# A change to a kernel

A Trainium2 kernel in raw Bass. Each change is traced through the code before it is run; then its result is given, and at the end why.

## The inputs

The reference program's inputs, by name, type and shape:

~~~text
x: float32 [16, 64, 256]
ctx_2048: float32 [16, 64, 256]
mask_BxSxS2_ff0: float32 [16, 64, 64]
g_xattn: float32 [2]
g_ffn: float32 [2]
L0_xattn_Wq: float32 [256, 256]
L0_xattn_bq: float32 [256]
L0_xattn_Wk: float32 [256, 256]
L0_xattn_bk: float32 [256]
L0_xattn_Wv: float32 [256, 256]
L0_xattn_bv: float32 [256]
L0_ffn_w_gate: float32 [1024, 256]
L0_ffn_w_up: float32 [1024, 256]
L0_ffn_w_down: float32 [256, 1024]
L0_ffn_ln_weight: float32 [1024]
L1_xattn_ln_w: float32 [256]
L1_xattn_ln_b: float32 [256]
L1_xattn_wq: float32 [2048, 256]
L1_xattn_wq_scale: float32 []
L1_xattn_q_in_scale: float32 [256]
L1_xattn_wqx: float32 [2048, 256]
L1_xattn_wqx_scale: float32 []
L1_xattn_qx_in_scale: float32 [256]
L1_xattn_wk: float32 [1024, 256]
L1_xattn_wk_scale: float32 []
L1_xattn_k_in_scale: float32 [256]
L1_xattn_wv: float32 [1024, 256]
L1_xattn_wv_scale: float32 []
L1_xattn_v_in_scale: float32 [256]
L1_xattn_w_kv_x: float32 [2048, 256]
L1_xattn_qln_w: float32 [128]
L1_xattn_qln_b: float32 [128]
L1_xattn_kln_w: float32 [128]
L1_xattn_kln_b: float32 [128]
L1_xattn_qxln_w: float32 [128]
L1_xattn_qxln_b: float32 [128]
L1_xattn_kxln_w: float32 [128]
L1_xattn_kxln_b: float32 [128]
L1_xattn_wproj: float32 [256, 4096]
L1_xattn_proj_w_scale: float32 []
L1_xattn_proj_in_scale: float32 []
L1_xattn_proj_smooth: float32 [4096]
L1_ffn_W1: float32 [7, 256, 256]
L1_ffn_Wg: float32 [7, 256, 256]
L1_ffn_W2: float32 [7, 256, 256]
L1_ffn_Ws1: float32 [256, 256]
L1_ffn_Wsg: float32 [256, 256]
L1_ffn_Ws2: float32 [256, 256]
L1_ffn_gate_w: float32 [256, 7]
L1_ffn_gate_b: float32 [7]
L1_ffn_biases: float32 [7]
~~~

## The kernel

This version passes the check below. Parts that the changes do not touch are left out, as marked.

~~~python
from contextlib import ExitStack, contextmanager
import concourse.bass as bass
from concourse import mybir
F32 = mybir.dt.float32
F32R = mybir.dt.float32r
BF16 = mybir.dt.bfloat16
U16 = mybir.dt.uint16
ALU = mybir.AluOpType
ACT = mybir.ActivationFunctionType
AX = mybir.AxisListType
P = 128
BATCH, SEQ, E = 16, 64, 256
TOK = BATCH * SEQ
TILES = TOK // P
# ... lines 15 to 18 left out
HEADS, KV, D = 16, 8, 128
EXPERTS, TOP_K = 7, 3
# ... lines 21 to 24 left out
LN_EPS, RMS_EPS, QUANT_EPS = 1e-5, 1e-6, 1e-5
# ... lines 26 to 38 left out
def flamingo_program(nc, t):
    ctx = ExitStack()
    with ctx:
        def sb(name, shape, dt=F32):
            return ctx.enter_context(nc.sbuf_tensor(name, shape, dt))
# ... lines 44 to 47 left out
            "half": sb("neg_half", [P, 32]),
# ... lines 49 to 53 left out
        with ExitStack() as right, ExitStack() as left:
# ... lines 55 to 62 left out
            k["wx"] = nc.dram_tensor("wx_parts", (3, 2, P, KT, Slots.CH), F32, kind="Internal").ap()
# ... lines 64 to 67 left out
class Slots:
    CH = 512
    COUNT = 9
    def __init__(self, nc, c):
        def each(name, n, shape):
            tensors = [c.enter_context(nc.sbuf_tensor(f"{name}{i}", shape, F32R)) for i in range(n)]
            return tensors, [nc.sbuf_base - (n - i) * KT * self.CH * 4 for i in range(n)]
        self.hi, self.hi_at = each("w_hi", self.COUNT, [P, KT, self.CH])
        self.lo, self.lo_at = each("w_lo", self.COUNT, [P, KT, self.CH])
        self.p_hi, self.p_hi_at = each("p_hi", 4, [P, 4, E])
        self.p_lo, self.p_lo_at = each("p_lo", 4, [P, 4, E])
class PassWeights:
    CH = 512
    def __init__(self, nc, c, k, slots, kinds, places, cross):
        self.nc, self.k, self.cross, self.kinds = nc, k, cross, kinds
        L = self.L = "x" if cross else "c"
        def sb(name, shape, dt=F32):
            return c.enter_context(nc.sbuf_tensor(f"{L}_{name}", shape, dt))
        self.smooth, self.ismooth = sb("smooth", [P, HEADS]), sb("ismooth", [P, HEADS])
        self.insc, self.wsc, self.sc = sb("insc", [P, 3, KT]), sb("wsc", [P, 3]), sb("sc", [P, 3, KT])
        self.lnp, self.pscale, self.coef = sb("lnp", [P, 4]), sb("pscale", [P, 2]), sb("coef", [P, 2])
        self.sums = sb("sums", [P, len(kinds), 8])
        self.hi, self.lo = [slots.hi[i] for i in places], [slots.lo[i] for i in places]
        self.raw = [nc.alloc_sbuf_tensor_at(f"{L}_raw{n}", [P, KT, self.CH], F32, offset=slots.lo_at[i]) for n, i in enumerate(places)]
    def semaphores(self, take):
        L = self.L
        self.small, self.scales = take(f"{L}_small"), take(f"{L}_scales")
        self.loaded = [take(f"{L}_loaded{i}") for i in range(len(self.kinds))]
        self.sum_done, self.mean_done, self.centred = take(f"{L}_wsum_done"), take(f"{L}_wmean_done"), take(f"{L}_centred")
        self.hi_done, self.lo_done = take(f"{L}_hi_done"), take(f"{L}_lo_done")
    def centred_count(self, n):
        return sum(kind in "qk" for kind, _ in self.kinds[:n + 1])
    def load_small(self, eng, t):
        x_ = "x" if self.cross else ""
        kinds = ("q",) if self.cross else ("q", "k", "v")
        small = [(self.insc[:, n, :], t[f"L1_{m}{x_}_in_scale"]) for n, m in enumerate(kinds)]
        small += [(self.wsc[:, n:n + 1], t[f"L1_w{m}{x_}_scale"].rearrange("(o n) -> o n", o=1).broadcast_to([P, 1])) for n, m in enumerate(kinds)]
        small += [(self.smooth[:], t["L1_smoothT"][:, HEADS * self.cross:HEADS * (self.cross + 1)])]
        small += [(self.lnp[:, n:n + 1], t[f"L1_{m}"].rearrange("(d o) -> d o", o=1))
# ... lines 107 to 110 left out
        for dst, src in small:
            eng.dma_start(dst, src).then_inc(self.small, 16)
    def load(self, sp, t, n):
        kind, i = self.kinds[n]
        source = {"q": "L1_wqxT" if self.cross else "L1_wqT", "k": "L1_wkT", "v": "L1_wvT"}[kind]
        sp.dma_start(self.raw[n][:], t[source][:, i * self.CH:(i + 1) * self.CH].rearrange("(c p) f -> p c f", p=P)).then_inc(self.loaded[n], 16)
    def scale(self, dve):
        V = self.nc.vector
        kinds = 1 if self.cross else 3
        dve.wait_ge(self.small, 16 * (2 * kinds + 7))
# ... lines 121 to 130 stand in the diff
        V.tensor_reduce(s, self.raw[n][:].rearrange("p c (h d) -> p (c h) d", d=D), AX.X, ALU.add).then_inc(self.sum_done, 1)
        dve.wait_ge(self.sum_done, self.centred_count(n))
        V.tensor_scalar(s, s, 1.0 / D, None, ALU.mult).then_inc(self.mean_done, 1)
    def centre(self, pool, n):
        pool.wait_ge(self.mean_done, self.centred_count(n))
        heads = self.raw[n][:].rearrange("p c (h d) -> p (c h) d", d=D)
        self.nc.gpsimd.tensor_tensor(heads, heads, bcast(self.sums[:, n, :], 2, D), ALU.subtract).then_inc(self.centred, 1)
    def high(self, act, n):
        kind = self.kinds[n][0]
        if kind in "qk":
# ... lines 141 to 147 stand in the diff
    def low(self, dve, n, earlier=False):
        if not earlier:
            dve.wait_ge(self.hi_done, n + 1)
        for c_ in range(KT):
            last = self.nc.vector.scalar_tensor_tensor(self.lo[n][:, c_, :], self.raw[n][:, c_, :], self.sc[:, "qkv".index(self.kinds[n][0]), c_:c_ + 1],
                                                       self.hi[n][:, c_, :].bitcast(F32), ALU.mult, ALU.subtract)
        last.then_inc(self.lo_done, 1)
class OutputWeights:
    CH = 512
# ... lines 157 to 162 left out
    def load(self, sp, t, i):
        at = self.first + i * self.CH
        sp.dma_start(self.raw[i][:], t["L1_wprojT"][at:at + self.CH, :].rearrange("(h d) f -> d h f", d=D)).then_inc(self.loaded[i], 16)
# ... lines 166 to 168 left out
    def low(self, pool, i):
        pool.wait_ge(self.hi_done, self.order.index(i) + 1)
        self.nc.gpsimd.tensor_tensor(self.lo[i], self.raw[i][:], self.hi[i].bitcast(F32), ALU.subtract).then_inc(self.lo_done, 1)
class Experts:
    NE, X, N = EXPERTS + 1, EXPERTS, ST * P
# ... lines 174 to 176 left out
    def __init__(self, nc, c, take, k, slots, qkT_at, banks, outputs):
        self.nc, self.k = nc, k
        def sb(name, shape, dt=F32):
            return c.enter_context(nc.sbuf_tensor("m_" + name, shape, dt))
        def over(name, shape, at, dt=F32):
            return nc.alloc_sbuf_tensor_at("m_" + name, shape, dt, offset=at)
        KB, N, X, NE = 1024, self.N, self.X, self.NE
# ... lines 184 to 193 left out
        self.gt, self.eq = over("gt", [P, ST, X * X], qkT_at + 8 * KB), over("eq", [P, ST, X * X], qkT_at + 9 * KB)
        self.h_hi = [over(f"h_hi{i}", [P, KT, N], at, F32R) for i, at in enumerate((slots.hi_at[0], slots.lo_at[0]))]
        self.h_lo = [over(f"h_lo{i}", [P, KT, N], at, F32R) for i, at in enumerate((slots.hi_at[1], slots.lo_at[1]))]
        self.gw, self.gb, self.eb, self.earlier = sb("gw", [P, KT, X]), sb("gb", [P, X]), sb("eb", [P, X]), sb("earlier", [P, X, X])
        self.lg, self.pr, self.bp, self.rank = (sb(n, [P, TILES, X]) for n in ("lg", "pr", "bp", "rank"))
        self.we, self.mx, self.sm = sb("we", [P, TILES, NE]), sb("mx", [P, TILES]), sb("sm", [P, TILES])
        self.stats, self.mv, self.ve, self.rs = sb("stats", [P, 2, 6]), sb("mv", [P, 2, 2]), sb("ve", [P, 2]), sb("rs", [P, 2])
        self.first, self.out = banks, outputs
        names = ("gates_loaded", "ones_made", "earlier_made", "w_hi_done", "w_lo_done", "stats_done", "mv_done", "ve_done", "rs_done", "normed",
                 "turned", "xnT_done", "xhi_done", "xlo_done", "logits_done", "lg_done", "mx_done", "sub_done", "exp_done", "sm_done", "rec_done",
# ... lines 204 to 212 left out
    def load_gates(self, sp, t):
        sp.dma_start(self.gw[:], t["L1_gate_w"].rearrange("(c p) x -> p c x", p=P)).then_inc(self.q["gates_loaded"], 16)
        for dst, src in ((self.gb, "L1_gate_b"), (self.eb, "L1_biases")):
            sp.dma_start(dst[:], t[src].rearrange("(o n) -> o n", o=1).broadcast_to([P, self.X])).then_inc(self.q["gates_loaded"], 16)
# ... lines 217 to 226 left out
    def make_earlier(self, pool):
        G, q = self.nc.gpsimd, self.q
        G.memset(self.earlier[:], 1.0).then_inc(q["ones_made"], 1)
        pool.wait_ge(q["ones_made"], 1)
        G.affine_select(out=self.earlier[:], in_=self.earlier[:], compare_op=ALU.is_gt, fill=0.0, base=0,
                        pattern=[[1, self.X], [-1, self.X]], channel_multiplier=0).then_inc(q["earlier_made"], 1)
# ... lines 233 to 243 left out
    def moments(self, dve, j):
        V, q, u = self.nc.vector, self.q, j % 2
        V.bn_stats(self.stats[:, u, :], self.k["x"][:, j, :]).then_inc(q["stats_done"], 1)
# ... lines 247 to 249 left out
        if j >= 2:
            dve.wait_ge(q["rs_done"], j - 1)
        V.tensor_scalar(self.ve[:, u:u + 1], self.mv[:, u, 1:2], 1.0, LN_EPS, ALU.mult, ALU.add).then_inc(q["ve_done"], 1)
    def rstd(self, pool, j):
        u = j % 2
        pool.wait_ge(self.q["ve_done"], j + 1)
        if j >= 2:
            pool.wait_ge(self.q["normed"], j - 1)
        self.nc.gpsimd.tensor_tensor(self.rs[:, u:u + 1], self.ve[:, u:u + 1], self.k["half"][:, 0:1], ALU.pow).then_inc(self.q["rs_done"], 1)
    def normalise(self, dve, j):
        u = j % 2
        dve.wait_ge(self.q["rs_done"], j + 1)
        if j >= 2:
            dve.wait_ge(self.q["turned"], j - 1)
        self.nc.vector.tensor_scalar(self.xn[:, u, :], self.k["x"][:, j, :], self.mv[:, u, 0:1], self.rs[:, u:u + 1],
                                     ALU.subtract, ALU.mult).then_inc(self.q["normed"], 1)
    def turn(self, pe, j, bank):
# ... lines 267 to 271 left out
        last.then_inc(self.q["turned"], 1)
    def keep(self, act, j, bank):
        act.wait_ge(self.q["turned"], j + 1)
# ... lines 275 to 277 left out
        turned = bank[:, 0:E].rearrange("p (c n) -> p c n", c=KT)
        self.nc.scalar.activation(self.xnT[:, j % 2], turned, ACT.Copy).then_inc(self.q["xnT_done"], 1)
        self.nc.scalar.activation(self.xT_hi[:, :, j * P:(j + 1) * P], turned, ACT.Copy).then_inc(self.q["xhi_done"], 1)
# ... lines 281 to 293 left out
    def keep_logits(self, dve, j, bank):
# ... lines 295 to 298 left out
        self.nc.vector.tensor_tensor(self.lg[:, j, :], bank[:, E:E + self.X], self.gb[:], ALU.add).then_inc(self.q["lg_done"], 1)
    def less_max(self, dve, s):
        V, q, r = self.nc.vector, self.q, slice(s * ST, (s + 1) * ST)
        dve.wait_ge(q["lg_done"], (s + 1) * ST)
        V.tensor_reduce(self.mx[:, r], self.lg[:, r, :], AX.X, ALU.max).then_inc(q["mx_done"], 1)
        dve.wait_ge(q["mx_done"], s + 1)
        V.tensor_tensor(self.lg[:, r, :], self.lg[:, r, :], bcast(self.mx[:, r], 2, self.X), ALU.subtract).then_inc(q["sub_done"], 1)
# ... lines 306 to 309 left out
    def route(self, dve, s):
        V, q, X, r = self.nc.vector, self.q, self.X, slice(s * ST, (s + 1) * ST)
        lg, pr, bp, rank, sm, gt, eq = self.lg[:, r, :], self.pr[:, r, :], self.bp[:, r, :], self.rank[:, r, :], self.sm[:, r], self.gt, self.eq
        dve.wait_ge(q["exp_done"], s + 1)
        V.tensor_reduce(sm, lg, AX.X, ALU.add).then_inc(q["sm_done"], 1)
# ... lines 315 to 317 left out
        V.tensor_tensor(pr, lg, bcast(sm, 2, X), ALU.mult).then_inc(q["pr_done"], 1)
        dve.wait_ge(q["pr_done"], s + 1)
        V.tensor_tensor(bp, pr, bcast(self.eb[:], 1, ST), ALU.add).then_inc(q["bp_done"], 1)
        dve.wait_ge(q["bp_done"], s + 1)
        other, own = bcast(bp, 2, X), bcast(bp, 3, X)
        V.tensor_tensor(gt[:].rearrange("p j (e o) -> p j e o", o=X), other, own, ALU.is_gt).then_inc(q["gt_done"], 1)
        V.tensor_tensor(eq[:].rearrange("p j (e o) -> p j e o", o=X), other, own, ALU.is_equal).then_inc(q["eq_done"], 1)
# ... lines 325 to 330 left out
        V.tensor_tensor(gt[:], gt[:], eq[:], ALU.add).then_inc(q["sum_done"], 1)
        dve.wait_ge(q["sum_done"], s + 1)
        V.tensor_reduce(rank.rearrange("p j x -> p (j x)"), gt[:].rearrange("p j (e o) -> p (j e) o", o=X), AX.X, ALU.add).then_inc(q["rank_done"], 1)
# ... lines 334 to 336 left out
        V.tensor_reduce(sm, rank, AX.X, ALU.add).then_inc(q["ws_done"], 1)
# ... lines 338 to 343 left out
        V.tensor_tensor(self.we[:, r, 1:self.NE], rank, bcast(sm, 2, X), ALU.mult).then_inc(q["we_done"], 1)
# ... lines 345 to 404 left out
    def add(self, dve, n):
        e, s = self.UNITS[n]
        for j in range(ST):
# ... lines 408 to 411 left out
            self.nc.vector.scalar_tensor_tensor(tile, self.out[j // 2][:, (j % 2) * E:(j % 2 + 1) * E], self.we[:, row, e:e + 1], tile,
                                                ALU.mult, ALU.add).then_inc(self.q["x_done"], 1)
class Norms:
    def __init__(self, nc, c, take, k):
        def sb(name, shape):
            return c.enter_context(nc.sbuf_tensor("ln_" + name, shape, F32))
        self.nc, self.k = nc, k
        self.sums, self.mv = sb("sums", [P, 2, ST, 6]), sb("mv", [P, 2, ST, 2])
        self.ve, self.rstd = sb("ve", [P, 2, ST]), sb("rstd", [P, 2, ST])
        self.sums_done, self.mv_done = take("ln_sums_done"), take("ln_mv_done")
        self.ve_done, self.rstd_done = take("ln_ve_done"), take("ln_rstd_done")
        self.normed = take("ln_normed")
    def moments(self, dve, n, twice=False):
        V, u = self.nc.vector, n % 2
        for j in range(ST):
            V.bn_stats(self.sums[:, u, j, :], self.tile(n, j)).then_inc(self.sums_done, 1)
# ... lines 428 to 432 left out
        V.tensor_scalar(self.ve[:, u, :], self.mv[:, u, :, 1], times, plus, ALU.mult, ALU.add).then_inc(self.ve_done, 1)
# ... lines 434 to 440 left out
    def on_pool(self, pool, n):
        pool.wait_ge(self.ve_done, n + 1)
        self.nc.gpsimd.tensor_tensor(self.rstd[:, n % 2, :], self.ve[:, n % 2, :], self.k["half"][:, 0:ST], ALU.pow).then_inc(self.rstd_done, 1)
class Ternary:
    def __init__(self, nc, c, take, k, values, raw, wsum):
        def sb(name, shape, dt=F32):
            return c.enter_context(nc.sbuf_tensor("tern_" + name, shape, dt))
# ... lines 448 to 451 left out
        self.inverse_done, self.scaled = take("tern_inverse_done"), take("tern_scaled")
# ... lines 453 to 468 left out
    def scale(self, act, n):
        act.wait_ge(self.inverse_done, 1)
        self.nc.scalar.activation(self.raw[n][:], self.raw[n][:], ACT.Identity, scale=self.inverse[:, n:n + 1],
                                  bias=self.k["magic"][:, 0:1]).then_inc(self.scaled, 1)
    def clip(self, dve, n):
        V = self.nc.vector
        dve.wait_ge(self.scaled, n + 1)
# ... lines 476 to 478 left out
def front(nc, t, k, weights, slots):
    with phase_semaphores(nc) as take, ExitStack() as c:
        FC = INNER // P
        N = ST * P
        W = 4 * KT
        UNITS = GROUPS * W
        def sb(name, shape, dt=F32):
            return c.enter_context(nc.sbuf_tensor("f_" + name, shape, dt))
        def over(name, shape, at, dt=F32):
            return nc.alloc_sbuf_tensor_at("f_" + name, shape, dt, offset=at)
        KB = 1024
        at = {}
# ... lines 491 to 518 left out
        CH, KC = 512, 2 * KV * D // 512
# ... lines 520 to 531 left out
        qn = xn
        bank = [c.enter_context(nc.psum_tensor(f"f_bank{i}", [P, 512], F32)) for i in range(8)]
        tp, qk, vo, scores_at = bank[0:2], bank[2:4], bank[4:6], bank[6]
        gp, up, yp = bank[2:4], bank[4:6], bank[0:2]
        turned = bank[6:8]
# ... lines 537 to 560 left out
        def _(sp):
# ... lines 562 to 583 left out
            sp.dma_start(w_ctx[:, 1], t['L1_wkvxT'][:, 1 * CH:2 * CH].rearrange('(c p) f -> p c f', p=P)).then_inc(q[f'wctx_loaded{1}'], 16)
            sp.dma_start(w_ctx[:, 2], t['L1_wkvxT'][:, 2 * CH:3 * CH].rearrange('(c p) f -> p c f', p=P)).then_inc(q[f'wctx_loaded{2}'], 16)
            sp.dma_start(w_ctx[:, 0], t['L1_wkvxT'][:, 0 * CH:1 * CH].rearrange('(c p) f -> p c f', p=P)).then_inc(q[f'wctx_loaded{0}'], 16)
# ... lines 587 to 589 left out
            sp.dma_start(w_ctx[:, 3], t['L1_wkvxT'][:, 3 * CH:4 * CH].rearrange('(c p) f -> p c f', p=P)).then_inc(q[f'wctx_loaded{3}'], 16)
# ... lines 591 to 599 left out
        def _(pool):
            G = nc.gpsimd
# ... lines 602 to 604 left out
            def centre_context(n):
                pool.wait_ge(q["cmean_done"], n + 1)
                heads = w_ctx[:, n].rearrange("p c (h d) -> p (c h) d", d=D)
# ... lines 608 to 610 left out
                G.tensor_tensor(r[:, s, :], ms[:, s, :], k["half"][:, 0:ST], ALU.pow).then_inc(q["r_done"], 1)
# ... lines 612 to 645 left out
        def _(dve):
# ... lines 647 to 737 left out
            def round_two(u0):
                two = (u0, u0 + 1)
# ... lines 740 to 850 left out
        def _(act):
            A = nc.scalar
            def keep_tokens(s):
                act.wait_ge(q["turned"], s + 1)
                for c_ in range(KT):
                    A.activation(anT[:, s, c_, :], tp[c_][:], ACT.Copy).then_inc(q["xnT_done"], 1)
            def keep_qk(s, n):
                dst, bias = ((qT, bq), (kT, bk))[n]
                for f in range(KT):
                    act.wait_ge(q["qk_done"], s * 4 + n * 2 + f + 1)
                    A.activation(dst[:, s, f, :], qk[f][:], ACT.Identity, bias=bias[:, f:f + 1]).then_inc(q["qk_kept"], 1)
            def exponent(s):
                act.wait_ge(q["sub_done"], s + 1)
                for b in range(2):
                    rows = slice(b * SEQ, (b + 1) * SEQ)
                    A.activation(probs[rows, s, :, b * SEQ:(b + 1) * SEQ], s_[rows, s], ACT.Exp).then_inc(q["exp_done"], 1)
            def keep_probs(s):
                act.wait_ge(q["pT_turned"], s + 1)
                A.activation(pT[:, s], tp[0][:].rearrange("p (n m) -> p n m", n=ST), ACT.Copy).then_inc(q["pT_kept"], 1)
            def keep_integers(s):
                for c_ in range(KT):
# ... lines 872 to 874 left out
                    A.activation(xqT[:, s, c_, :], turned[c_][:], ACT.Identity, bias=k["unmagic"][:, 0:1]).then_inc(q["xqT_done"], 1)
            def gated(s, n):
# ... lines 877 to 882 left out
                A.activation(silu[:, i % 2, :], gp[i % 2][:], ACT.Silu, scale=dg[:, s, n // 2:n // 2 + 1]).then_inc(q["silu_done"], 1)
            def square(s, j):
                i = s * ST + j
                act.wait_ge(q["h_done"], 2 * i + 2)
                if i > 0:
                    act.wait_ge(q["ssq_done"], i)
                A.activation(junk[:], h[:, s, j, :], ACT.Square, accum_out=ssq[:, s, j:j + 1]).then_inc(q["ssq_done"], 1)
            def keep_hidden(s, j):
                i = s * ST + j
                for half in range(2):
                    act.wait_ge(q["hturned"], 2 * i + half + 1)
# ... lines 894 to 897 left out
            def keep_context(e):
# ... lines 899 to 901 left out
                A.activation(kept[:, e % 4, :], context_bank(e)[:], ACT.Copy).then_inc(q["ctx_kept"], 1)
            def weigh_tokens(s):
                act.wait_ge(q["ln_loaded"], 96)
                act.wait_ge(q["qturned"], s + 1)
                for c_ in range(KT):
                    A.activation(lnT[s][:, c_, :], tq[s][c_][:], ACT.Identity, bias=lb[:, c_:c_ + 1],
                                 scale=lw[:, c_:c_ + 1]).then_inc(q["lnT_done"], 1)
            def over_scale(u):
# ... lines 910 to 915 left out
                A.activation(out, lnT[s][:, w % KT, :], ACT.Copy, scale=inv[:, w:w + 1]).then_inc(q["over_done"], 1)
# ... lines 917 to 926 left out
            A.activation(k['gate'][:], gate_raw[:], ACT.Tanh).then_inc(q['gate_made'], 1)
# ... lines 928 to 1013 left out
        def _(pe):
            T = nc.tensor
            def turn(s):
# ... lines 1017 to 1022 left out
                last.then_inc(q["turned"], 1)
# ... lines 1024 to 1041 left out
            def scores(s):
# ... lines 1043 to 1049 left out
                last.then_inc(q["sc_done"], 1)
# ... lines 1051 to 1093 left out
            def turn_hidden(s, j):
                i = s * ST + j
                pe.wait_ge(hr_done[s], j + 1)
                for half in range(2):
                    if i == 0:
                        pe.wait_ge(q["xqT_done"], (GROUPS - 1) * KT + half + 1)
                    else:
                        pe.wait_ge(q["hT_done"], 2 * i + half - 1)
# ... lines 1102 to 1216 left out
def grouped_attention(nc, t, k, slots, own, ctx, own_out, ctx_out):
    with phase_semaphores(nc) as take, ExitStack() as c:
        def sb(name, shape, dt=F32):
            return c.enter_context(nc.sbuf_tensor(f"g_{name}", shape, dt))
        def ps(name):
            return c.enter_context(nc.psum_tensor(f"g_{name}", [P, 512], F32))
        CH = 512
        NN, NV, NP = 6, 2, 4
        NORMS = 4
        LAST = 2 * TILES - 1
        GH = KV // 2
        qkT = sb("qkT", [P, 2, HEADS + KV, P])
        qkT_at = nc.sbuf_base - 2 * (HEADS + KV) * P * 4
        v = sb("v", [P, 2, KV * D])
# ... lines 1231 to 1238 stand in the diff
        yb, kb = (sb(name, [P, 2, 2 * CH], BF16) for name in ("yb", "kb"))
        ksq, kve, krs = sb("ksq", [P, KV, D + 1]), sb("kve", [P, TILES * KV]), sb("krs", [P, TILES * KV])
        cat = sb("cat", [P, 2, 2 * GH, P], F32R)
        late_kept = [pT[:, i].rearrange("p g m -> p (g m)") for i in range(2)]
        late_kept += [nc.alloc_sbuf_tensor_at(f"g_late_kept{i}", [P, CH], F32, offset=nc.sbuf_base - (2 - i) * CH * 4)[:] for i in range(2)]
# ... lines 1244 to 1246 left out
        op = c.enter_context(nc.psum_tensor("g_op", [P, 2, CH], F32))
# ... lines 1248 to 1251 left out
        CHUNKS = (("k", 0), ("q", 0), ("q", 1), ("k", 1), ("q", 2), ("q", 3), ("v", 0), ("v", 1))
        OWN_PLACE = {("q", 0): 0, ("q", 1): 1, ("q", 2): 2, ("q", 3): 3, ("k", 0): 4, ("k", 1): 5, ("v", 0): 6, ("v", 1): 7}
        OWN_BANK, CTX_BANK = (0, 1, 0, 1, 2, 0, 1, 2), {1: 1, 2: 0, 4: 1, 5: 0}
        OUT_BANK = 2
# ... lines 1256 to 1262 stand in the diff
        q = {n: take(f"g_{n}") for n in names}
        stored = [q[f"stored{i}"] for i in range(4)]
        k_loaded, v_loaded = [q["k_loaded0"], q["k_loaded1"]], [q["v_loaded0"], q["v_loaded1"]]
# ... lines 1266 to 1269 left out
        def cross(n):
            return n >= TILES
        def weights(n):
            return ctx if cross(n) else own
        def projected(n, i):
            if not cross(n):
                return n * 8 + i + 1
# ... lines 1277 to 1298 stand in the diff
            return 16 * ((n - TILES - par) // 2 + 1)
        with nc.Block() as block:
            @block.sync
            def _(sp):
                def norm_keys(n):
                    if n > 0:
                        sp.wait_ge(q["kve_done"], n)
                    sp.dma_start(ksq[:, :, 0:D], k["kvx"][n, :, 0:2 * CH].rearrange("p (h d) -> p h d", d=D)).then_inc(q["kn_loaded"], 16)
# ... lines 1307 to 1311 left out
                for e in range(TILES):
                    sp.wait_ge(q["ctx_kept"], e + 1)
                    sp.dma_start(k["kvx"][e, :, CH:2 * CH], late_kept[e % 4]).then_inc(stored[e % 4], 16)
# ... lines 1315 to 1329 left out
                def values(n):
                    sp.dma_start(v[:, n % 2, :], k["kvx"][n - TILES, :, 2 * CH:4 * CH]).then_inc(v_loaded[n % 2], 16)
                def keys(n, i):
                    sp.dma_start(kraw[i][:], k["kvx"][n - TILES, :, i * CH:(i + 1) * CH]).then_inc(k_loaded[i], 16)
                def back(m, after):
                    sp.wait_ge(q["qkv_done"], projected(TILES - 1, after))
# ... lines 1336 to 1342 left out
                sp.wait_ge(q["qkv_done"], projected(TILES - 1, 7))
                keys(TILES, 0)
                keys(TILES, 1)
                sp.wait_ge(q["pv_done"], (TILES - 2) * 2 + 2)
                values(TILES)
# ... lines 1348 to 1356 stand in the diff
                    if n == TILES + 2:
                        sp.wait_ge(q["yh_done"], 2 * TILES)
                        for i in range(moe.RING):
# ... lines 1360 to 1369 left out
            def _(pool):
                G = nc.gpsimd
                def copy_tile(n):
                    if n > 1:
                        pool.wait_ge(q["qkv_done"], projected(n - 2, 5 if cross(n - 2) else 7))
# ... lines 1375 to 1380 left out
                    views = slice(3, 4) if cross(n) else slice(0, 3)
                    at = (n % TILES) * P
                    G.tensor_copy(xqc[:, n % 2, 0:KT * (views.stop - views.start)], k["xq"][:, views, :, at:at + P].rearrange("p v c n -> p (v c) n")).then_inc(q["xqc_done"], 1)
                def rstd(n, i):
# ... lines 1385 to 1391 stand in the diff
                    G.tensor_tensor(krs[:, heads], kve[:, heads], k["half"][:, 0:KV], ALU.pow).then_inc(q["krs_done"], 1)
                def normalise(n, h):
                    e3 = ex[:, h, :].rearrange("p (g s) -> p g s", s=SEQ)
                    pool.wait_ge(q["rec_done"], n * 2 + h + 1)
                    G.tensor_tensor(e3, e3, bcast(rc[:, h, :], 2, SEQ), ALU.mult).then_inc(q["pn_done"], 1)
                def fp8(n, h):
# ... lines 1398 to 1402 left out
                        pool.wait_ge(stored[3], 32)
                    if n > 0:
                        pool.wait_ge(q["yh_done"], n * 2 + h - 1)
# ... lines 1406 to 1412 stand in the diff
                    rstd(n, 1)
                    rstd(n, 2)
                    own_out.low(pool, 2)
# ... lines 1416 to 1422 left out
                def both(n):
# ... lines 1424 to 1426 left out
                    if not cross(m):
# ... lines 1428 to 1441 left out
                    if not cross(m):
# ... lines 1443 to 1450 left out
                    if not cross(n):
# ... lines 1452 to 1482 left out
                        moe.low(pool, i)
            @block.vector
            def _(dve):
# ... lines 1486 to 1498 stand in the diff
                    at = measured(n, i)
                    dve.wait_ge(q["rs_done"], at + 1)
                    if n > 0 or i >= 2:
                        dve.wait_ge(q["turned"], n * NN + i - 1)
                    V.tensor_tensor(qn[:, i % 2, :].rearrange("p (h d) -> p h d", d=D), bank(n, i)[:].rearrange("p (h d) -> p h d", d=D),
                                    bcast(rs[:, at % NORMS, :], 2, D), ALU.mult).then_inc(q["qn_done"], 1)
                def less_max(n, h):
                    dve.wait_ge(q["sc_done"], n * 2 + h + 1)
                    s3 = sp_[:].rearrange("p (g s) -> p g s", s=SEQ)
                    V.tensor_reduce(mx[:, h, :], s3, AX.X, ALU.max).then_inc(q["max_done"], 1)
                    dve.wait_ge(q["max_done"], n * 2 + h + 1)
                    if n > 0:
                        dve.wait_ge(q["pt_done"], n * 2 + h - 1)
                    V.tensor_tensor(ex[:, h, :].rearrange("p (g s) -> p g s", s=SEQ), s3, bcast(mx[:, h, :], 2, SEQ),
                                    ALU.subtract).then_inc(q["sub_done"], 1)
                def total(n, h):
                    e3 = ex[:, h, :].rearrange("p (g s) -> p g s", s=SEQ)
                    dve.wait_ge(q["exp_done"], n * 2 + h + 1)
                    V.tensor_reduce(sm[:, h, :], e3, AX.X, ALU.add).then_inc(q["sum_done"], 1)
# ... lines 1518 to 1521 left out
                def unload(n, h):
                    dve.wait_ge(q["pv_done"], n * 2 + h + 1)
# ... lines 1524 to 1536 left out
                def lift(n, h):
                    dve.wait_ge(q["k_done"], n * 2 + h + 1)
                    V.tensor_tensor(yb[:, h, :], yb[:, h, :], kb[:, h, :], ALU.add).then_inc(q["big_done"], 1)
                def round_tokens(view, group, name):
                    y, power_ = k["xq"][:, view, :, group * ST * P:(group + 1) * ST * P], kb[:, 0, :].rearrange("p (c n) -> p c n", c=KT)
                    done = view + 1 if group else 1
                    V.tensor_scalar(y, y, FP8_MAX, -FP8_MAX, ALU.min, ALU.max).then_inc(q[name + "_clipped"], 1)
                    dve.wait_ge(q[name + "_clipped"], done)
                    V.tensor_scalar(power_.bitcast(U16), y.bitcast(U16), 0x7F80, None, ALU.bitwise_and).then_inc(q[name + "_abs"], 1)
                    dve.wait_ge(q[name + "_abs"], done)
                    V.tensor_scalar(power_, power_, FP8_NORMAL, FP8_LIFT, ALU.max, ALU.mult).then_inc(q[name + "_power"], 1)
                    dve.wait_ge(q[name + "_power"], done)
                    V.tensor_tensor(y, y, power_, ALU.add).then_inc(q[name + "_big"], 1)
                    dve.wait_ge(q[name + "_big"], done)
# ... lines 1551 to 1562 left out
                def add_x(n):
                    tile = k["x"][:, n % TILES, :]
                    dve.wait_ge(q["yh_done"], 2 * n + 2)
                    if n >= TILES:
                        dve.wait_ge(q["x_done"], n - TILES + 1)
                    V.scalar_tensor_tensor(tile, proj[OUT_BANK][:, 0:E], weights(n).coef[:, 1:2], tile, ALU.mult, ALU.add).then_inc(q["x_done"], 1)
                def token_moments(j):
                    dve.wait_ge(q["x_done"], TILES + j + 1)
# ... lines 1571 to 1584 stand in the diff
                    own.low(dve, 7, True)
                    scale(n, 4)
# ... lines 1587 to 1593 stand in the diff
                    sums(m, 0)
                    sums(m, 1)
                    if n == 0:
                        late_tokens(2)
# ... lines 1598 to 1603 left out
                    scale(m, 1)
                    if n > 0:
                        add_x(n - 1)
                    key_sums(n)
# ... lines 1608 to 1614 stand in the diff
                    power(n, 0)
                    scale(m, 4)
# ... lines 1617 to 1623 stand in the diff
                def both_cross(n):
                    m = n + 1
                    if n - 1 in TOKENS:
                        moe.keep_logits(dve, TOKENS[n - 1], proj[OUT_BANK])
# ... lines 1628 to 1631 left out
                    total(n, 0)
                    sums(m, 2)
                    if n in TOKENS:
# ... lines 1635 to 1641 stand in the diff
                        if n == TILES + 2:
                            dve.wait_ge(q["xqc_done"], TILES)
                        moe.normalise(dve, TOKENS[n])
# ... lines 1645 to 1648 left out
                    clip(n, 0)
                    sums(m, 5)
                    power(n, 0)
# ... lines 1652 to 1658 stand in the diff
                ahead(0)
                for n in range(TILES - 1):
                    both_own(n)
# ... lines 1662 to 1695 left out
                moe.add(dve, 0)
# ... lines 1697 to 1700 left out
                moe.add(dve, 1)
# ... lines 1702 to 1705 left out
                moe.add(dve, 2)
# ... lines 1707 to 1709 left out
                moe.add(dve, 3)
                for n in range(5, UNITS):
                    moe.hidden(dve, n, 0)
                    moe.hidden(dve, n, 1)
                    moe.add(dve, n - 1)
                moe.add(dve, UNITS - 1)
# ... lines 1716 to 1728 stand in the diff
                        act.wait_ge(stored[e % 4], 16)
                    A.activation(late_kept[e % 4], op[:, e % 2], ACT.Copy).then_inc(q["ctx_kept"], 1)
                def key_squares(n):
# ... lines 1732 to 1739 stand in the diff
                        source, by = kraw[half], krs[:, first:first + 4]
                    else:
                        act.wait_ge(q["rs_done"], measured(n, i) + 1)
                        source, by = bank(n, i), rs[:, measured(n, i) % NORMS, :]
                    if n > 0 or i >= 2:
                        act.wait_ge(q["turned"], n * NN + i - 1)
                    for h in range(4):
                        last = A.activation(qn[:, i % 2, h * D:(h + 1) * D], source[:, h * D:(h + 1) * D], ACT.Copy, scale=by[:, h:h + 1])
                    last.then_inc(q["kn_done"], 1)
                def keep_qk(n, i):
                    act.wait_ge(q["turned"], n * NN + i + 1)
                    kind, at = CHUNKS[i]
                    w, at = (0, 4 * at) if kind == "q" else (2, HEADS + 4 * at)
                    lnp = weights(n).lnp
                    A.activation(qkT[:, n % 2, at:at + 4, :], turns[TURN_BANK[i]][:].rearrange("p (h m) -> p h m", h=4), ACT.Identity,
                                 bias=lnp[:, w + 1:w + 2], scale=lnp[:, w:w + 1]).then_inc(q["tev_done"], 1)
                def keep_v(n, i):
                    if not cross(n):
                        act.wait_ge(q["qkv_done"], projected(n, NN + i))
                        A.activation(v[:, n % 2, i * CH:(i + 1) * CH], bank(n, NN + i)[:], ACT.Copy).then_inc(q["vev_done"], 1)
                def exponent(n, h):
                    act.wait_ge(q["sub_done"], n * 2 + h + 1)
                    A.activation(ex[:, h, :], ex[:, h, :], ACT.Exp, scale=D ** -0.5).then_inc(q["exp_done"], 1)
                def ready_exponent():
                    A.activation(sm[:, 1, 0:1], k["half"][:, 0:1], ACT.Exp)
                def keep_pT(n, h):
                    act.wait_ge(q["pt_done"], n * 2 + h + 1)
                    if n == 0:
                        act.wait_ge(stored[h], 32)
                    A.activation(pT[:, h], turns[PROBS_BANK[h]][:].rearrange("p (g m) -> p g m", g=GH), ACT.Copy).then_inc(q["ptev_done"], 1)
                def over_scale(u):
                    view = u // KT
                    A.activation(k["xq"][:, view, u % KT, ST * P:TOK], k["late"][:, u % KT, :], ACT.Copy, scale=k["inv"][:, u:u + 1]).then_inc(q["over_done"], 1)
                def split_query(i):
                    if i > 0:
                        act.wait_ge(q["hi_stored"], 16 * i)
                    ctx.high(act, i)
# ... lines 1777 to 1800 stand in the diff
                    keep_context(5)
                    keep_context(6)
                    keep_qk(n, 3)
                    keep_v(n, 0)
# ... lines 1805 to 1819 stand in the diff
                    if n == 0:
                        own_out.high(act, 1)
# ... lines 1822 to 1839 stand in the diff
                        split_query((n + 1) // 2)
                    keep_qk(m, 5)
                def both_cross(n):
                    m = n + 1
                    scale(m, 0)
                    if cross(n):
                        keep_qk(n, 3)
                        keep_qk(n, 4)
# ... lines 1848 to 1856 stand in the diff
                    keep_qk(m, 0)
                    if n in (TILES - 1, TILES):
                        ctx_out.high(act, 2 * (n - TILES + 1) + 1)
# ... lines 1860 to 1873 stand in the diff
                for n in range(TILES - 1, LAST):
                    both_cross(n)
                for i in range(3, NN):
# ... lines 1877 to 1879 left out
                act.wait_ge(q["qkv_done"], projected(LAST, 5))
# ... lines 1881 to 1909 left out
            def _(pe):
                T = nc.tensor
                def project(n, i):
                    kind, at = CHUNKS[i]
                    if i == 0:
                        pe.wait_ge(q["xqc_done"], n + 1)
# ... lines 1916 to 1919 left out
                    if i in BANK_BEFORE:
                        after_scale(pe, n, BANK_BEFORE[i])
                    if n == 0 and i >= NN:
                        pe.wait_ge(own.lo_done, i - NN + 1)
                    products(n, i, "qkv".index(kind), OWN_PLACE[kind, at])
                def project_context(n, i):
                    at = CHUNKS[i][1]
                    if i == 1:
                        pe.wait_ge(q["xqc_done"], n + 1)
# ... lines 1929 to 1940 left out
                def products(n, i, view, place):
# ... lines 1942 to 1945 left out
                    last.then_inc(q["qkv_done"], 1)
# ... lines 1947 to 1952 left out
                def turn(n, i):
                    after_scale(pe, n, i)
                    if i == 0 and n > 0:
                        pe.wait_ge(q["tev_done"], n * NN - 1)
                    if i in (1, 3):
                        pe.wait_ge(q["tev_done"], n * NN + i)
                    if i == 2 and n > 0:
                        pe.wait_ge(q["ptev_done"], n * 2 - 1)
                    if i == 4:
                        pe.wait_ge(q["tev_done"], n * NN + 2)
                        if n > 0:
                            pe.wait_ge(q["ptev_done"], n * 2)
                    if i == 5:
                        pe.wait_ge(q["tev_done"], n * NN + 4)
# ... lines 1967 to 1972 left out
                    last.then_inc(q["turned"], 1)
                def scores(n, h):
                    pe.wait_ge(q["tev_done"], n * NN + (h + 1) * NN // 2)
# ... lines 1976 to 1983 left out
                    last.then_inc(q["sc_done"], 1)
                def turn_p(n, h):
                    pe.wait_ge(q["pn_done"], n * 2 + h + 1)
                    done = 0 if n == LAST else (0, 2)[h]
                    pe.wait_ge(q["tev_done"], n * NN + NN + done)
                    for g in range(GH):
                        last = T.transpose(turns[PROBS_BANK[h]][:, g * P:(g + 1) * P], ex[:, h, g * P:(g + 1) * P], k["ident"][:])
                    last.then_inc(q["pt_done"], 1)
                def attend(n, h):
# ... lines 1993 to 2007 left out
                    last.then_inc(q["pv_done"], 1)
                def output_half(n, h):
# ... lines 2010 to 2025 left out
                    last.then_inc(q["yh_done"], 1)
# ... lines 2027 to 2146 left out
def kernel(**a):
# ... lines 2148 to 2154 left out
    def turned(name):
# ... lines 2156 to 2186 left out
~~~

## The check

Each version is built for the chip and then run in the instruction-level simulator with its race detector on. The run must end, and the outputs must be finite and agree with the reference within bounds. A version can fail by a data race, a semaphore race, a deadlock, NaN or inf, wrong values, a read of memory that it has not written, or a refusal by the build. The simulator fills memory that was never written with NaN and refuses most reads of bytes that still belong to an earlier tile.

## Change 1, to the kernel above

~~~diff
--- before.py
+++ after.py
@@ -121,10 +121,12 @@
         for n in range(kinds):
             V.tensor_scalar(self.sc[:, n, :], self.insc[:, n, :], self.wsc[:, n:n + 1], None, ALU.mult).then_inc(self.scales, 1)
         V.reciprocal(self.ismooth[:], self.smooth[:]).then_inc(self.scales, 1)
+        for w in (0,) if self.cross else (0, 2):
+            V.tensor_scalar(self.lnp[:, w:w + 1], self.lnp[:, w:w + 1], D ** 0.5, None, ALU.mult).then_inc(self.scales, 1)
         V.tensor_tensor(self.coef[:, 0:1], self.pscale[:, 0:1], self.pscale[:, 1:2], ALU.mult).then_inc(self.scales, 1)
-        dve.wait_ge(self.scales, kinds + 2)
+        made = kinds + (3 if self.cross else 4)
+        dve.wait_ge(self.scales, made)
         V.tensor_tensor(self.coef[:, 1:2], self.coef[:, 0:1], self.k["gate"][:, 1:2], ALU.mult).then_inc(self.scales, 1)
-        self.scaled = kinds + 3
     def mean(self, dve, n):
         V, s = self.nc.vector, self.sums[:, n, :]
         dve.wait_ge(self.loaded[n], 16)
@@ -141,7 +143,7 @@
             act.wait_ge(self.centred, self.centred_count(n))
         else:
             act.wait_ge(self.loaded[n], 16)
-        act.wait_ge(self.scales, 4 if self.cross else 6)
+        act.wait_ge(self.scales, 5 if self.cross else 8)
         for c_ in range(KT):
             last = self.nc.scalar.activation(self.hi[n][:, c_, :], self.raw[n][:, c_, :], ACT.Copy, scale=self.sc[:, "qkv".index(kind), c_:c_ + 1])
         last.then_inc(self.hi_done, 1)
@@ -1231,8 +1233,9 @@
         xqc = sb("xqc", [P, 2, 3 * KT, P], F32R)
         xqc_at = nc.sbuf_base - 2 * 3 * KT * P * 4
         kraw = [nc.alloc_sbuf_tensor_at(f"g_kraw{i}", [P, CH], F32, offset=xqc_at + (i * 3 + 1) * KT * P * 4) for i in range(2)]
-        sq = sb("sq", [P, 2, 4, D + 1])
-        ve, rs, qn = sb("ve", [P, NORMS, 4]), sb("rs", [P, NORMS, 4]), sb("qn", [P, 2, CH])
+        sb("unused", [P, 984])
+        ve, vp = sb("ve", [P, NORMS, 2, 6]), sb("vp", [P, NORMS, 4])
+        rs, qn = sb("rs", [P, NORMS, 4]), sb("qn", [P, 2, CH])
         ex = sb("ex", [P, 2, CH])
         mx, sm, rc = sb("mx", [P, 2, 8]), sb("sm", [P, 2, 8]), sb("rc", [P, 2, 8])
         pT = sb("pT", [P, 2, GH, P])
@@ -1256,7 +1259,7 @@
         BANK_BEFORE = {0: -1, 2: 0, 3: 1, 5: 2, 6: 3, 7: 4}
         TURN_BANK, PROBS_BANK = (0, 0, 1, 1, 0, 1), (1, 0)
         CTX_PLACE = {0: 8, 1: 4, 2: 0, 3: 1}
-        names = ("eps_made", "xqc_done", "qkv_done", "turned", "sc_done", "pt_done", "pv_done", "yh_done", "sq_done", "tev_done",
+        names = ("eps_made", "xqc_done", "qkv_done", "turned", "sc_done", "pt_done", "pv_done", "yh_done", "vp_done", "tev_done",
                  "vev_done", "exp_done", "ptev_done", "qn_done", "kn_done", "max_done", "sub_done", "sum_done", "rec_done",
                  "pn_done", "q1_done", "clipped", "abs_done", "k_done", "big_done", "cat_done", "x_done", "ve_done", "rs_done",
                  "ctx_done", "ctx_kept", "stored0", "stored1", "stored2", "stored3", "over_done", "early_clipped", "early_abs", "early_power", "early_big", "early_done", "late_clipped", "late_abs", "late_power", "late_big", "late_done", "k_loaded0", "k_loaded1", "kn_loaded", "ksq_done", "kve_done", "krs_done", "v_loaded0", "v_loaded1", "hi_stored", "lo_stored", "back1", "back2", "back3")
@@ -1277,22 +1280,22 @@
             return TILES * 8 + (n - TILES) * NP + (1, 2, 4, 5).index(i) + 1
         def bank(n, i):
             return proj[CTX_BANK[i] if cross(n) else OWN_BANK[i]]
+        def act_scales(n):
+            return (0, 2, 3, 5)
         def after_scale(eng, n, i):
             if i < 0:
                 n, i = n - 1, i + NN
             if n < 0:
                 return
-            if i in (0, 3):
-                eng.wait_ge(q["kn_done"], n * 2 + i // 3 + 1)
-            else:
-                eng.wait_ge(q["qn_done"], n * NP + (1, 2, 4, 5).index(i) + 1)
+            act = i in act_scales(n)
+            done = sum((i_ in act_scales(n_)) == act for n_ in range(n + 1) for i_ in range(NN if n_ < n else i + 1))
+            eng.wait_ge(q["kn_done"] if act else q["qn_done"], done)
         def measured(n, i):
             return n * NN + i if not cross(n) else TILES * NN + (n - TILES) * NP + (1, 2, 4, 5).index(i)
         def measured_before(eng, n, i):
             at = measured(n, i) - NORMS
             if at >= TILES * NN:
-                n, i = TILES + (at - TILES * NN) // NP, (1, 2, 4, 5)[at % NP]
-                eng.wait_ge(q["qn_done"], n * NP + (1, 2, 4, 5).index(i) + 1)
+                after_scale(eng, TILES + (at - TILES * NN) // NP, (1, 2, 4, 5)[at % NP])
             elif at >= 0:
                 after_scale(eng, at // NN, at % NN)
         def loads_of(n, par):
@@ -1348,9 +1351,9 @@
                 for i in range(4):
                     ctx_out.load(sp, t, i)
                 for n in range(TILES + 1, LAST + 1):
-                    sp.wait_ge(q["kn_done"], (n - 1) * 2 + 1)
+                    after_scale(sp, n - 1, 0)
                     keys(n, 0)
-                    sp.wait_ge(q["kn_done"], (n - 1) * 2 + 2)
+                    after_scale(sp, n - 1, 3)
                     keys(n, 1)
                     sp.wait_ge(q["pv_done"], (n - 2) * 2 + 2)
                     values(n)
@@ -1385,7 +1388,10 @@
                     at = measured(n, i)
                     measured_before(pool, n, i)
                     pool.wait_ge(q["ve_done"], at + 1)
-                    G.tensor_tensor(rs[:, at % NORMS, :], ve[:, at % NORMS, :], k["half"][:, 0:4], ALU.pow).then_inc(q["rs_done"], 1)
+                    G.tensor_scalar(vp[:, at % NORMS, :].rearrange("p (a b) -> p a b", b=2), ve[:, at % NORMS, :, 2::3], D * LN_EPS, None,
+                                    ALU.add).then_inc(q["vp_done"], 1)
+                    pool.wait_ge(q["vp_done"], at + 1)
+                    G.tensor_tensor(rs[:, at % NORMS, :], vp[:, at % NORMS, :], k["half"][:, 0:4], ALU.pow).then_inc(q["rs_done"], 1)
                 def key_rstd(n):
                     heads = slice(n * KV, (n + 1) * KV)
                     pool.wait_ge(q["kve_done"], n + 1)
@@ -1406,7 +1412,6 @@
                     G.tensor_tensor(cat[:, h].rearrange("p h (b s) -> p b h s", b=2), yb[:, h, :].rearrange("p (b h s) -> p b h s", b=2, s=SEQ),
                                     kb[:, h, :].rearrange("p (b h s) -> p b h s", b=2, s=SEQ), ALU.subtract).then_inc(q["cat_done"], 1)
                 def ahead(n):
-                    G.memset(sq[:, :, :, D:D + 1], LN_EPS).then_inc(q["eps_made"], 1)
                     copy_tile(0)
                     rstd(n, 0)
                     G.memset(ksq[:, :, D:D + 1], LN_EPS).then_inc(q["eps_made"], 1)
@@ -1486,13 +1491,16 @@
                 V = nc.vector
                 def sums(n, i):
                     at = measured(n, i)
-                    dve.wait_ge(q["sq_done"], at + 1)
+                    dve.wait_ge(q["qkv_done"], projected(n, i))
                     if at >= NORMS:
                         dve.wait_ge(q["rs_done"], at - NORMS + 1)
-                    V.tensor_reduce(ve[:, at % NORMS, :], sq[:, at % 2], AX.X, ALU.add).then_inc(q["ve_done"], 1)
+                    for two in range(2):
+                        heads = bank(n, i)[:, two * 2 * D:(two + 1) * 2 * D].rearrange("p (h d) -> p d h", d=D)
+                        last = V.bn_stats(ve[:, at % NORMS, two, :], heads)
+                    last.then_inc(q["ve_done"], 1)
                 def key_sums(n):
                     if n == 0:
-                        dve.wait_ge(q["eps_made"], 2)
+                        dve.wait_ge(q["eps_made"], 1)
                     dve.wait_ge(q["ksq_done"], n + 1)
                     V.tensor_reduce(kve[:, n * KV:(n + 1) * KV], ksq[:], AX.X, ALU.add).then_inc(q["kve_done"], 1)
                 def scale(n, i):
@@ -1571,14 +1579,12 @@
                     moe.moments(dve, j)
                 def ahead(n):
                     early_tokens()
-                    dve.wait_ge(q["eps_made"], 1)
                     sums(n, 0)
                     own.low(dve, 6, True)
                     sums(n, 1)
                     ctx.mean(dve, 0)
                     scale(n, 1)
                     sums(n, 2)
-                    scale(n, 2)
                     sums(n, 3)
                     sums(n, 4)
                     late_tokens(0)
@@ -1587,7 +1593,6 @@
                     sums(n, 5)
                     ctx.scale(dve)
                     late_tokens(1)
-                    scale(n, 5)
                 def both_own(n):
                     m = n + 1
                     less_max(n, 0)
@@ -1608,7 +1613,6 @@
                     sums(m, 2)
                     total(n, 1)
                     sums(m, 3)
-                    scale(m, 2)
                     sums(m, 4)
                     unload(n, 0)
                     clip(n, 0)
@@ -1617,7 +1621,6 @@
                     sums(m, 5)
                     unload(n, 1)
                     clip(n, 1)
-                    scale(m, 5)
                     power(n, 1)
                     lift(n, 0)
                     lift(n, 1)
@@ -1635,7 +1638,6 @@
                         token_moments(TOKENS[n])
                     scale(m, 1)
                     less_max(n, 1)
-                    scale(m, 2)
                     if n == TILES - 1:
                         key_sums(n)
                     if n in TOKENS:
@@ -1652,7 +1654,6 @@
                     lift(n, 0)
                     scale(m, 4)
                     unload(n, 1)
-                    scale(m, 5)
                     clip(n, 1)
                     power(n, 1)
                     lift(n, 1)
@@ -1716,13 +1717,6 @@
             @block.scalar
             def _(act):
                 A = nc.scalar
-                def square(n, i):
-                    at = measured(n, i)
-                    act.wait_ge(q["qkv_done"], projected(n, i))
-                    if at >= 2:
-                        act.wait_ge(q["ve_done"], at - 1)
-                    A.activation(sq[:, at % 2, :, 0:D], bank(n, i)[:].rearrange("p (h d) -> p h d", d=D), ACT.Square,
-                                 scale=D ** -0.5).then_inc(q["sq_done"], 1)
                 def keep_context(e):
                     act.wait_ge(q["ctx_done"], e + 1)
                     if e >= 4:
@@ -1732,8 +1726,8 @@
                     act.wait_ge(q["kn_loaded"], 16 * (n + 1))
                     A.activation(ksq[:, :, 0:D], ksq[:, :, 0:D], ACT.Square, scale=D ** -0.5).then_inc(q["ksq_done"], 1)
                 def scale(n, i):
-                    half = CHUNKS[i][1]
-                    if cross(n):
+                    kind, half = CHUNKS[i]
+                    if cross(n) and kind == "k":
                         act.wait_ge(q["krs_done"], n - TILES + 1)
                         act.wait_ge(k_loaded[half], 16 * (n - TILES + 1))
                         first = (n - TILES) * KV + 4 * half
@@ -1777,24 +1771,19 @@
                 def ahead(n):
                     keep_context(0)
                     over_scale(0)
-                    square(n, 0)
                     ready_exponent()
                     over_scale(1)
-                    square(n, 1)
                     scale(n, 0)
                     keep_context(1)
                     own_out.high(act, 2)
-                    square(n, 2)
                     keep_qk(n, 0)
                     keep_context(2)
                     over_scale(2)
-                    square(n, 3)
                     keep_qk(n, 1)
-                    square(n, 4)
                     keep_context(3)
+                    scale(n, 2)
                     scale(n, 3)
                     keep_qk(n, 2)
-                    square(n, 5)
                     keep_context(4)
                     over_scale(3)
                     own_out.high(act, 3)
@@ -1805,15 +1794,14 @@
                     keep_context(7)
                     for u in range(4, 8):
                         over_scale(u)
+                    scale(n, 5)
                     keep_qk(n, 4)
                     keep_qk(n, 5)
                     keep_v(n, 1)
                 def both_own(n):
                     m = n + 1
-                    square(m, 0)
                     if n == 0:
                         own_out.high(act, 0)
-                    square(m, 1)
                     exponent(n, 0)
                     if n == 0:
                         split_query(0)
@@ -1822,18 +1810,16 @@
                     scale(m, 0)
                     key_squares(n)
                     exponent(n, 1)
-                    square(m, 2)
                     keep_qk(m, 0)
                     keep_pT(n, 0)
-                    square(m, 3)
                     keep_qk(m, 1)
-                    square(m, 4)
+                    scale(m, 2)
                     scale(m, 3)
-                    square(m, 5)
                     keep_pT(n, 1)
                     keep_qk(m, 2)
                     keep_v(m, 0)
                     keep_qk(m, 3)
+                    scale(m, 5)
                     keep_qk(m, 4)
                     keep_v(m, 1)
                     if n in (1, 3, 5):
@@ -1848,9 +1834,7 @@
                         keep_qk(n, 5)
                     else:
                         key_squares(n)
-                    square(m, 1)
                     exponent(n, 0)
-                    square(m, 2)
                     if n in (TILES - 1, TILES):
                         ctx_out.high(act, 2 * (n - TILES + 1))
                     keep_pT(n, 0)
@@ -1860,14 +1844,14 @@
                     exponent(n, 1)
                     if n in MATRIX:
                         moe.high(act, MATRIX[n])
-                    square(m, 4)
                     keep_qk(m, 1)
+                    scale(m, 2)
                     scale(m, 3)
-                    square(m, 5)
                     keep_pT(n, 1)
                     keep_qk(m, 2)
                     if n in TOKENS:
                         moe.keep(act, TOKENS[n], proj[OUT_BANK])
+                    scale(m, 5)
                 ahead(0)
                 for n in range(TILES - 1):
                     both_own(n)
~~~

### Trace

1. The diff in its order.
 - `PassWeights.scale`: `lnp` columns 0 (and 2 for own) are multiplied by `D ** 0.5`. The `scales` counts change and `self.scaled` goes.
 - `high`: the `scales` wait becomes 5 or 8.
 - Buffers: `sq` goes. `unused`, a wider `ve` and a new `vp` come.
 - Names: `sq_done` becomes `vp_done`.
 - `act_scales`, `after_scale` and `measured_before`: kn/qn counts are recomputed. The SP key loads now use `after_scale`.
 - Pool `rstd`: a `tensor_scalar` comes before the pow. One `eps_made` memset is removed.
 - DVE `sums`: `bn_stats` reads PSUM directly. `key_sums` waits for `eps_made` 1. `scale(.,2)` and `scale(.,5)` leave the DVE.
 - ACT: `square` is removed, and `scale(.,2)` and `scale(.,5)` are added.

2. `scales` counts. Own increments: 3 products, 1 reciprocal, 2 lnp, 1 coef make 7, and `made = 3 + 4 = 7`. The last coef product makes 8, and `high` waits for 8. Cross: 1+1+1+1 = 4, `made` = 4, final 5, and `high` waits for 5. The old constants (6, 4) fit the same count without the lnp products. The lnp columns arrive under `small`, which is waited for in full before the scaling. `self.scaled` has no printed reader in this class; `Ternary.scaled` belongs to another object.

3. Who orders the ACT read of `lnp` in `keep_qk`? For ctx, `split_query` runs `ctx.high` on ACT with `wait_ge(self.scales, 5)` before the cross passes. For own, `high` waits for 8; its calls are not printed, but `own.low(dve, 6, True)` in `ahead` shows that the own high parts come earlier. Closed on the printed lines.

4. Space. Old: `sq` 2*4*129*4 = 4128 bytes plus `ve` 64, in all 4192. New: 984*4 = 3936, `ve` 4*2*6*4 = 192, `vp` 64, in all 4192. Later tensors keep their addresses. Nothing reads `unused`.

5. Arithmetic. The view `"p (h d) -> p d h"` over two heads streams head 0 and head 1 alternately, 256 elements. The printed code takes elements 2 and 5 of each six as the even and odd second moments. If these are count times variance, as the six-number layout implies, each is D*var for one head. `vp = D*var + D*LN_EPS`, so the pow gives rstd/sqrt(D), and the sqrt(D) in `lnp` restores it. The bias column is untouched, as it must be. The old code used mean square; the q and k weights are centred per head, so each head's mean is zero and both agree.
 Context keys use `krs` from `ksq` with the `D ** -0.5` square, a true rstd. They take `ctx.lnp` column 2, which the cross branch `(0,)` leaves unscaled. Consistent. The head order of `vp`, `(a b)` with a = pair and b = parity, is 2*two + parity, the head index used by `by[:, h:h + 1]`.

6. Operand legality. `bn_stats` has one PSUM input, which VectorE may read, and an SBUF output of 6 contiguous values. The GpSimd operands `ve` and `vp` are both in SBUF. `ve[:, slot, :, 2::3]` is [P,2,2], equal to the `vp` view. Whether the builder takes a three-dimensional `bn_stats` input is not shown, and the Trainium skill does not say; this is a residual risk.

7. Slots of `ve`, `vp` and `rs`, all indexed by at % 4. `sums` at 4 waits for `rs_done` >= 1; that pow followed `wait_ge(q["vp_done"], 1)`, so the Pool read of `ve` slot 0 is finished. `vp` slot 0 is rewritten at 4 only after `measured_before` saw the scale of at 0, which itself waited for `rs_done` 1. The Pool read after write has its own wait on `vp_done`, at + 1. Two `bn_stats` share one increment on the last; the Trainium skill's PSUM page states that VectorE's queue is strict FIFO, and the next VectorE instruction waits for the pipeline to empty. Closed.

8. kn/qn counts. ACT now issues 0, 2, 3, 5 for each n and DVE issues 1, 4. `after_scale(0,2)`: kn 2. `(0,3)`: kn 3. `(0,4)`: qn 2. `(8,0)`: 8*4+1 = 33 kn. `(15,5)`: 64 kn. ACT program order: `ahead` has 0, 2, 3, 5; `both_own` has `scale(m,0)`, 2, 3, 5; `both_cross` the same. DVE has 1 then 4 everywhere. Each semaphore has a single incrementing engine. The SP loads of `kraw` for n = 9 wait for kn 33 and 35, the scales of (8,0) and (8,3). Correct. `measured_before` at 52 maps to (8,1), since 48 % 4 = 0; qn is then 17, the right count.

9. PSUM bank reuse. Does a project overwrite a bank still being read by `bn_stats`? Project (n,2) waits for the scale of (n,0), which waited for `rs_done`, then `vp_done`, `ve_done` and both `bn_stats`. The same chain covers 3 after 1, 5 after 2, 6 after 3, 7 after 4 and the next 0 after 5. ACT reads the bank only after `rs_done`, so DVE and ACT do not meet there. `project_context`'s bank waits are left out.

10. `eps_made`. One increment remains, for `ksq`, and `key_sums` waits for 1. The other memset, its wait and its buffer go together. `square` took its waits on `qkv_done` and `ve_done` with it; `sums` now holds the `qkv_done` wait itself.

11. Deadlock from moving scales onto ACT, `ahead`. `scale(0,2)` stands after `keep_qk(0,1)`, which needs `turned` 2, so DVE `scale(0,1)`, which needs only rs 2. Then `scale(0,2)` needs rs 3 and turned 1; `scale(0,3)` needs rs 4 and turned 2. Pool `rstd(0,4)` needs kn 1 and `rstd(0,5)` needs qn 1. `scale(0,5)` needs turned 4, hence `keep_qk(0,2)` first, as placed. `keep_v(0,0)` before it needs project 6, which needs kn 3, already issued. Where PE puts `turn(0,5)` relative to context 7, and project 5 relative to turn 1, is left out.

12. A middle trip, `both_own(n)`, m = n+1. `keep_pT(n,0)` precedes `scale(m,2)`, and `turn(m,2)` needs exactly that ptev count, 2n+1. `scale(m,3)` needs `sums(m,3)`, which DVE issues after `total(n,1)`, whose exponent ACT has already issued. DVE `unload(n,0)` needs `keep_pT(n,0)`, earlier on ACT. `scale(m,4)` needs turned m*6+3, which needs ACT `scale(m,2)`, earlier. `scale(m,5)` needs `sums(m,5)`, which DVE reaches after `unload(n,0)` and `scale(m,4)`; neither waits for a later ACT instruction. `rstd(m,3)` waits for the scale of (n,5), from the previous ACT trip. No cycle.

13. Cross trips. `scale(m,5)` ends the trip and needs turned m*6+4, so `keep_qk(m,2)`, printed before it. The next trip's `scale(m+1,0)` needs turned (m+1)*6-1, i.e. `turn(m,4)` from DVE `scale(m,4)`, before `unload(n,1)`; that turn needs only tev m*6+2 and ptev 2m, both issued. DVE `scale(m+1,1)` needs `turn(m,5)`, fed by ACT `scale(m,5)` and by `keep_qk(m,3)` early in the next trip. The last trip's 3 to 5 are kept by the closing `range(3, NN)` loop. No cycle.

14. Weighing. Counts, space, scale factors and slot reuse all close. What remains is the unprinted PE order and the builder's view of a strided `bn_stats` input. The riskiest new access is the DVE read of the projection bank, closed by `dve.wait_ge(q["qkv_done"], projected(n, i))` before it and by `after_scale` before the bank is rewritten. The forecast is a pass.

Verdict before the run: it passes the check (chance of passing: 77 in 100).

### Result

The version passed the check. It also gave the right result on a Trainium2 chip.

## Why change 1 passed

A near version failed with a data race:

~~~text
RaceCondition: Single-core race (core 0)
READ(f_lnT1_94) without proper synchronization with prior op WRITE(g_late_kept0_1511) which is Activation instruction #133, but this READ is only synchronized with Activation instructions through #129.
Prior Instruction I-4184 : ACT Activation wait:S[g_ctx_done]>=3 out=[dt.float32@g_late_kept0_1511_set:[[512, 128], [1, 512]]] in=[dt.float32@g_op_set:[[1024, 128], [1, 512]], 0, 1, 0] func=ActivationFunctionType.Copy  update:S[g_ctx_kept]++1
[cut]
~~~

From that version to this one:

~~~diff
--- before.py
+++ after.py
@@ -1234,4 +1234,5 @@
         xqc_at = nc.sbuf_base - 2 * 3 * KT * P * 4
         kraw = [nc.alloc_sbuf_tensor_at(f"g_kraw{i}", [P, CH], F32, offset=xqc_at + (i * 3 + 1) * KT * P * 4) for i in range(2)]
+        sb("unused", [P, 984])
         ve, vp = sb("ve", [P, NORMS, 2, 6]), sb("vp", [P, NORMS, 4])
         rs, qn = sb("rs", [P, NORMS, 4]), sb("qn", [P, 2, CH])
~~~

The place most easily broken is the address of `late_kept`. Its second pair is allocated at `offset=nc.sbuf_base - (2 - i) * CH * 4`, so every byte removed before it moves it. The change removes `sq` (4128 bytes) and widens `ve`. The old pair took 4128 + 64 = 4192 bytes; the new `ve` and `vp` take 192 + 64 = 256. The line `sb("unused", [P, 984])` adds 3936 and restores 4192, so the later tensors keep their addresses.

The near version lacks only that line, and its `g_late_kept0` lies 3936 bytes lower. The message shows the ACT copy that waits for `g_ctx_done` >= 3, which is `keep_context(2)` writing `late_kept[2]`, meeting a read of `f_lnT1`. That name is the front phase's `lnT`, whose address is not printed. The reader is not named; likely it is `over_scale`, reading `k["late"]`, which is issued right after `keep_context(2)`.

The rule comes from the code and the message: tensors placed by address may overlap live data of another phase, and where nothing synchronizes their accesses, only their exact placement keeps them apart. The near version on a chip: not run.

The trace in hindsight. The forecast was right. Step 4 decided it: 4192 bytes before and after, recounted, and "Later tensors keep their addresses". It did not say which tensor depends on that, and step 14 ranked the projection bank read as riskiest instead.

Step 7 is false in "the next VectorE instruction waits for the pipeline to empty": the Trainium skill's VectorE page says a next op that is not held starts earlier.

Step 3 (the own `high` calls), step 9 (context banks) and step 11 (PE order) rested on left-out lines. The pass settles for the build the doubt on the three-dimensional `bn_stats` input, and for this run the PE order; the chip run gave the right result as well.

To carry over. When a change drops or resizes a buffer allocated before tensors placed by `nc.sbuf_base` offsets, add up the bytes and check that those tensors still land where they did, since a shift can lay them over another phase's live data.
